# A change to a kernel

A Trainium2 kernel in Tile. Each change is traced through the code before it is run; then its result is given, and at the end why.

## The inputs

From the reference program:

~~~python
kernel_name = 'mk_xattn_ffn_d2_seqx_r4_23f0f0'
~~~

The reference program's inputs, by name, type and shape:

~~~text
x: float32 [2, 1024, 256]
ctx_1024: float32 [2, 64, 256]
L0_xattn_Wq: float32 [256, 512]
L0_xattn_Wk: float32 [256, 512]
L0_xattn_Wv: float32 [256, 512]
L0_xattn_Wo: float32 [512, 256]
L0_xattn_bo: float32 [256]
L0_ffn_W1: float32 [8, 1024, 256]
L0_ffn_b1: float32 [8, 1024]
L0_ffn_W2: float32 [8, 256, 1024]
L0_ffn_b2: float32 [8, 256]
L1_xattn_Wq: float32 [256, 256]
L1_xattn_Wk: float32 [256, 256]
L1_xattn_Wv: float32 [256, 256]
L1_xattn_Wo: float32 [256, 256]
L1_ffn_gamma_x: float32 [256]
L1_ffn_gamma_slot: float32 [256]
L1_ffn_slot_embeds: float32 [8, 128, 256]
L1_ffn_w1: float32 [256, 1024]
L1_ffn_w2: float32 [1024, 256]
~~~

## The kernel

This version passes the check below.

~~~python
from contextlib import ExitStack
import concourse.bass as bass
import concourse.tile as tile
from concourse import mybir
from concourse.bass import ds, ts
from concourse.masks import make_identity
from concourse._compat import with_exitstack
FP = mybir.dt.float32
AF = mybir.ActivationFunctionType
ALU = mybir.AluOpType
AX = mybir.AxisListType
PSUM = bass.MemoryType.PSUM
P = 128
B = 2
S = 1024
D = 256
DC = D // P
NK = 64
QT = 4
QN = QT * P
NQ = B * S // QN
LN_EPS = 1e-5
RMS_EPS = 1e-12
H0, DH0, WIN, KJ = 8, 64, 4, 16
C0 = H0 * DH0 // P
NBW = B * WIN
NG, FF = 8, 1024
OC = FF // P
GN = B * S // NG
H1, DH1 = 16, 16
C1 = H1 * DH1 // P
NPR = 4
NSLOT = 1024
EC = NSLOT // P
ST = S // P
XW = D + 2
@with_exitstack
def tile_kernel(
    ctx: ExitStack,
    tc: tile.TileContext,
    x: bass.AP,
    ctxT: bass.AP,
    peT: bass.AP,
    wq0T: bass.AP,
    wk0: bass.AP,
    wv0: bass.AP,
    wo0: bass.AP,
    bo0: bass.AP,
    w1: bass.AP,
    b1: bass.AP,
    w2T: bass.AP,
    b2: bass.AP,
    wq1T: bass.AP,
    wk1T: bass.AP,
    wv1T: bass.AP,
    wo1T: bass.AP,
    gxT: bass.AP,
    gsT: bass.AP,
    slots_in: bass.AP,
    m1: bass.AP,
    m2: bass.AP,
    out: bass.AP,
):
    nc = tc.nc
    const = ctx.enter_context(tc.tile_pool(name="const", bufs=1))
    stat = ctx.enter_context(tc.tile_pool(name="stat", bufs=4))
    psum = ExitStack()
    ps = [
        psum.enter_context(tc.tile_pool(name=f"ps_{i}", bufs=4, space=PSUM)) for i in range(2)
    ]
    def bank(name, side=0):
        return ps[side].tile([P, 512], FP, tag="bank", name=name)
    ident = const.tile([P, P], FP, name="ident")
    make_identity(nc, ident)
    ones = const.tile([P, P], FP, name="ones")
    nc.gpsimd.memset(ones, 1.0)
    p_half = const.tile([P, QT], FP, name="p_half")
    nc.gpsimd.memset(p_half, 0.5)
    m_half = const.tile([P, QT], FP, name="m_half")
    nc.gpsimd.memset(m_half, -0.5)
    xq = [const.tile([P, QT, D], FP, name=f"x{q}") for q in range(NQ)]
    b1s = const.tile([P, NG, OC], FP, name="b1s")
    gx = const.tile([P, DC], FP, name="gx")
    gs = const.tile([P, DC], FP, name="gs")
    ggx = const.tile([P, DC], FP, name="ggx")
    parity = const.tile([P, 2], FP, name="parity")
    nc.vector.tensor_reduce(
        parity,
        ident.rearrange("p (hp e d) -> p e hp d", e=2, d=DH1),
        AX.XY,
        ALU.add,
    )
    seT = const.tile([P, DC, NSLOT], FP, name="seT")
    def rows(ap, p=P):
        return ap.rearrange("(c p) n -> p c n", p=p)
    def moments(xt, name):
        st = stat.tile([P, QT, 6], FP, tag="bn", name=f"bn_{name}")
        mv = stat.tile([P, QT, 2], FP, tag="mv", name=f"mv_{name}")
        for t in range(QT):
            nc.vector.bn_stats(st[:, t, :], xt[:, t, :])
            nc.vector.bn_aggr(mv[:, t, :], st[:, t, :])
        rstd = stat.tile([P, QT], FP, tag="rstd", name=f"rstd_{name}")
        nc.gpsimd.tensor_scalar(rstd, mv[:, :, 1], LN_EPS, None, ALU.add)
        nc.gpsimd.tensor_tensor(rstd, rstd, m_half, ALU.pow)
        return mv, rstd
    def transposed(src, dst, name, side=0):
        for c in range(DC):
            pt = bank(f"pt_{name}_{c}", side)
            for t in range(QT):
                nc.tensor.transpose(pt[:, ts(t, P)], src[:, t, ts(c, P)], ident)
            nc.any.tensor_copy(dst[:, c, :], pt)
    with (
        tc.tile_pool(name="w1p", bufs=1, side="right") as w1p,
        tc.tile_pool(name="ln", bufs=2, side="right") as lnp,
    ):
        wq1s = w1p.tile([P, DC, D], FP, name="wq1s")
        wk1s = w1p.tile([P, DC, D], FP, name="wk1s")
        wv1s = w1p.tile([P, DC, D], FP, name="wv1s")
        wo1s = w1p.tile([P, DC, D], FP, name="wo1s")
        se = w1p.tile([P, EC, D], FP, name="se")
        ctxd = w1p.tile([P, DC, B, 2, NK], FP, name="ctxd")
        def layernorm(xt, name, side=0):
            mv, rstd = moments(xt, name)
            hn = lnp.tile([P, QT, D], FP, tag="hn", name=f"hn_{name}")
            for t in range(QT):
                nc.vector.tensor_scalar(
                    hn[:, t, :], xt[:, t, :], mv[:, t, 0:1], rstd[:, t : t + 1],
                    ALU.subtract, ALU.mult,
                )
            hT = lnp.tile([P, DC, QN], FP, tag="hT", name=f"hT_{name}")
            transposed(hn, hT, name, side)
            return hT
        with (
            tc.tile_pool(name="wff", bufs=2) as wff,
            tc.tile_pool(name="ffc", bufs=1) as ffc,
        ):
            b2z = ffc.tile([P, NG, D], FP, name="b2z")
            bo_bc = ffc.tile([P, D], FP, name="bo_bc")
            with tc.tile_pool(name="p0", bufs=1) as p0, tc.tile_pool(name="a0", bufs=2) as a0:
                pes = p0.tile([P, DC, NK], FP, name="pes")
                wk0s = p0.tile([P, DC, H0 * DH0], FP, name="wk0s")
                wv0s = p0.tile([P, DC, H0 * DH0], FP, name="wv0s")
                wq0s = p0.tile([P, C0, D], FP, name="wq0s")
                wo0s = p0.tile([P, C0, D], FP, name="wo0s")
                for e in range(2):
                    for b in range(B):
                        nc.scalar.dma_start(
                            out=ctxd[:, :, b, e, :], in_=rows(ctxT)[:, :, ts(b, NK)]
                        )
                nc.scalar.dma_start(out=pes, in_=rows(peT))
                nc.sync.dma_start(out=wk0s, in_=rows(wk0))
                nc.sync.dma_start(out=wq0s, in_=rows(wq0T))
                xr = x.rearrange("(q t p) d -> q p t d", t=QT, p=P)
                nc.sync.dma_start(out=xq[0], in_=xr[0])
                nc.sync.dma_start(out=wv0s, in_=rows(wv0))
                nc.sync.dma_start(out=wo0s, in_=rows(wo0))
                for q in range(1, NQ):
                    nc.sync.dma_start(out=xq[q], in_=xr[q])
                nc.scalar.dma_start(out=bo_bc, in_=bo0.partition_broadcast(P))
                nc.scalar.dma_start(out=b1s, in_=b1.rearrange("g (p c) -> p g c", c=OC))
                nc.gpsimd.memset(b2z, 0.0)
                nc.scalar.dma_start(out=b2z[0:1], in_=b2.unsqueeze(0))
                nc.scalar.dma_start(out=gx, in_=gxT)
                nc.scalar.dma_start(out=gs, in_=gsT)
                hcT = p0.tile([P, DC, B, NK], FP, name="hcT")
                nc.vector.tensor_tensor(
                    hcT,
                    ctxd[:, :, :, 0, :],
                    pes.unsqueeze(2).to_broadcast([P, DC, B, NK]),
                    ALU.add,
                )
                kT = p0.tile([P, C0, P], FP, name="kT")
                vblk = p0.tile([P, C0, NBW, 2, KJ], FP, name="vblk")
                nc.gpsimd.memset(vblk, 0.0)
                pk = bank("pk0")
                for c in range(C0):
                    for dc in range(DC):
                        nc.tensor.matmul(
                            pk[:, ts(c, P)],
                            lhsT=wk0s[:, dc, ts(c, P)],
                            rhs=hcT[:, dc].rearrange("p b j -> p (b j)"),
                            start=(dc == 0),
                            stop=(dc == DC - 1),
                        )
                nc.vector.tensor_copy(kT, pk.rearrange("p (c n) -> p c n", c=C0))
                pv = bank("pv0")
                for c in range(C0):
                    for dc in range(DC):
                        nc.tensor.matmul(
                            pv[:, ts(c, P)],
                            lhsT=wv0s[:, dc, ts(c, P)],
                            rhs=hcT[:, dc].rearrange("p b j -> p (b j)"),
                            start=(dc == 0),
                            stop=(dc == DC - 1),
                        )
                for c in range(C0):
                    for e in range(2):
                        r = slice(e * DH0, (e + 1) * DH0)
                        nc.vector.tensor_copy(
                            vblk[r, c, :, e, :],
                            pv[r, ts(c, P)].rearrange("p (w j) -> p w j", j=KJ),
                        )
                wk = p0.tile([P, DC, NBW, H0 * KJ], FP, name="wk")
                for dc in range(DC):
                    pws = [bank(f"pwk_{dc}_{e}", dc) for e in range(2)]
                    for c in range(C0):
                        for e in range(2):
                            r = slice(e * DH0, (e + 1) * DH0)
                            nc.tensor.matmul(
                                pws[e][:, ts(c, P)],
                                lhsT=wq0s[r, c, ts(dc, P)],
                                rhs=kT[r, c, :],
                                start=True,
                                stop=True,
                            )
                    wkv = wk[:, dc].rearrange("p w (c e j) -> p e c w j", e=2, c=C0)
                    for e in range(2):
                        nc.vector.tensor_copy(
                            wkv[:, e], pws[e].rearrange("p (c w j) -> p c w j", c=C0, j=KJ)
                        )
                vw = p0.tile([P, NBW, D], FP, name="vw")
                for g in range(NBW // 2):
                    pw = bank(f"pvw_{g}", g % 2)
                    for i in range(2):
                        for c in range(C0):
                            nc.tensor.matmul(
                                pw[ds(32 * c, 32), ts(i, D)],
                                lhsT=vblk[:, c, 2 * g + i].rearrange("p e j -> p (e j)"),
                                rhs=wo0s[:, c, :],
                                start=True,
                                stop=True,
                            )
                    nc.any.tensor_copy(
                        vw[:, ts(g, 2), :], pw.rearrange("p (w n) -> p w n", w=2)
                    )
                for q in range(NQ):
                    hT = layernorm(xq[q], f"a0_{q}")
                    nc.gpsimd.tensor_tensor(
                        xq[q], xq[q], bo_bc.unsqueeze(1).to_broadcast([P, QT, D]), ALU.add
                    )
                    psc = bank(f"psc_{q}")
                    for t in range(QT):
                        for dc in range(DC):
                            nc.tensor.matmul(
                                psc[:, ts(t, P)],
                                lhsT=hT[:, dc, ts(t, P)],
                                rhs=wk[:, dc, (q * QT + t) // 2, :],
                                start=(dc == 0),
                                stop=(dc == DC - 1),
                            )
                    NGR = QT * H0
                    pscv = psc.rearrange("p (g j) -> p g j", j=KJ)
                    mx = stat.tile([P, NGR], FP, tag="mx", name=f"mx_{q}")
                    nc.vector.tensor_reduce(mx, pscv, AX.X, ALU.max)
                    e_t = a0.tile([P, NGR, KJ], FP, tag="e_t", name=f"e_{q}")
                    nc.vector.tensor_tensor(
                        e_t, pscv, mx.unsqueeze(2).to_broadcast([P, NGR, KJ]), ALU.subtract
                    )
                    nc.scalar.activation(e_t, e_t, AF.Exp, scale=DH0**-0.5)
                    sm = stat.tile([P, NGR], FP, tag="sm", name=f"sm_{q}")
                    nc.vector.tensor_reduce(sm, e_t, AX.X, ALU.add)
                    nc.vector.reciprocal(sm, sm)
                    at = a0.tile([P, NGR, KJ], FP, tag="at", name=f"at_{q}")
                    nc.vector.tensor_tensor(
                        at, e_t, sm.unsqueeze(2).to_broadcast([P, NGR, KJ]), ALU.mult
                    )
                    atf = at.rearrange("p g j -> p (g j)")
                    pat = bank(f"pat_{q}")
                    for t in range(QT):
                        nc.tensor.transpose(pat[:, ts(t, P)], atf[:, ts(t, P)], ident)
                    atT = a0.tile([P, QN], FP, tag="atT", name=f"atT_{q}")
                    nc.any.tensor_copy(atT, pat)
                    for i in range(2):
                        po = bank(f"po0_{q}_{i}")
                        for k in range(2):
                            t = 2 * i + k
                            nc.tensor.matmul(
                                po[:, ts(k, D)],
                                lhsT=atT[:, ts(t, P)],
                                rhs=vw[:, (q * QT + t) // 2, :],
                                start=True,
                                stop=True,
                            )
                        xi = xq[q][:, ts(i, 2), :]
                        nc.vector.tensor_tensor(
                            xi, xi, po.rearrange("p (t d) -> p t d", t=2), ALU.add
                        )
            mts, bss = [], []
            for g in range(NG):
                w1g = wff.tile([P, OC, D], FP, tag="w1g", name=f"w1g_{g}")
                nc.sync.dma_start(out=w1g, in_=w1[g].rearrange("(p c) n -> p c n", c=OC))
                w2g = wff.tile([P, OC, D], FP, tag="w2g", name=f"w2g_{g}")
                nc.sync.dma_start(out=w2g, in_=w2T[g].rearrange("(p c) n -> p c n", c=OC))
                if g == NG - 1:
                    for t_, s_ in (
                        (wk1s, wk1T), (wv1s, wv1T), (wq1s, wq1T), (wo1s, wo1T),
                        (se, slots_in),
                    ):
                        nc.sync.dma_start(out=t_, in_=rows(s_))
                pm = bank(f"pmt_{g}", 1)
                for hc in range(DC):
                    for oc in range(OC):
                        nc.tensor.matmul(
                            pm[:, ts(hc, D)],
                            lhsT=w1g[:, oc, ts(hc, P)],
                            rhs=w2g[:, oc, :],
                            start=(oc == 0),
                            stop=(oc == OC - 1),
                        )
                mt = ffc.tile([P, DC, D], FP, name=f"mt_{g}")
                nc.any.tensor_copy(mt, pm.rearrange("p (c n) -> p c n", c=DC))
                mts.append(mt)
                acc = b2z[:, g, :]
                for oc in range(OC):
                    nc.vector.scalar_tensor_tensor(
                        acc, w2g[:, oc, :], b1s[:, g, oc : oc + 1], acc, ALU.mult, ALU.add
                    )
                pb = bank(f"pbs_{g}", 1)
                nc.tensor.matmul(pb[:, 0:D], lhsT=ones, rhs=acc, start=True, stop=True)
                bs = ffc.tile([P, D], FP, name=f"bs_{g}")
                nc.any.tensor_copy(bs, pb[:, 0:D])
                bss.append(bs)
            for q in range(NQ):
                hT = layernorm(xq[q], f"f0_{q}")
                for i in range(QN // GN):
                    g = q * (QN // GN) + i
                    xg = xq[q][:, ts(i, 2), :]
                    nc.gpsimd.tensor_tensor(
                        xg, xg, bss[g].unsqueeze(1).to_broadcast([P, 2, D]), ALU.add
                    )
                    po = bank(f"po_{g}")
                    for t in range(2):
                        for dc in range(DC):
                            nc.tensor.matmul(
                                po[:, ts(t, D)],
                                lhsT=hT[:, dc, ds(i * GN + t * P, P)],
                                rhs=mts[g][:, dc, :],
                                start=(dc == 0),
                                stop=(dc == DC - 1),
                            )
                    nc.vector.tensor_tensor(
                        xg, xg, po.rearrange("p (t d) -> p t d", t=2), ALU.add
                    )
        with (
            tc.tile_pool(name="a1c", bufs=1, side="right") as a1c,
            tc.tile_pool(name="a1", bufs=2, side="right") as a1,
        ):
            sq = a1c.tile([P, D], FP, name="sq")
            sn = a1c.tile([P, EC], FP, name="sn")
            p_half8 = a1c.tile([P, EC], FP, name="p_half8")
            nc.gpsimd.memset(p_half8, 0.5)
            for c in range(EC):
                nc.scalar.activation(
                    sq, se[:, c, :], AF.Square, accum_out=sn[:, c : c + 1]
                )
            nc.gpsimd.tensor_tensor(sn, sn, p_half8, ALU.pow)
            nc.vector.tensor_scalar(sn, sn, RMS_EPS, None, ALU.max)
            nc.vector.reciprocal(sn, sn)
            nc.vector.tensor_scalar(sn, sn, float(D) ** 0.5, None, ALU.mult)
            for c in range(EC):
                nc.vector.tensor_scalar(
                    se[:, c, :], se[:, c, :], sn[:, c : c + 1], None, ALU.mult
                )
            nc.vector.tensor_tensor(ggx, gx, gs, ALU.mult)
            for dc in range(DC):
                for h in range(EC // 4):
                    pt = bank(f"pse_{dc}_{h}", 1)
                    for c in range(4):
                        nc.tensor.transpose(pt[:, ts(c, P)], se[:, 4 * h + c, ts(dc, P)], ident)
                    nc.vector.tensor_scalar(
                        seT[:, dc, ts(h, 512)], pt, ggx[:, dc : dc + 1], None, ALU.mult
                    )
            kblk = a1c.tile([P, C1, B, 2, NK], FP, name="kblk")
            pk = bank("pk1", 1)
            for c in range(C1):
                for dc in range(DC):
                    nc.tensor.matmul(
                        pk[:, ts(c, P)],
                        lhsT=wk1s[:, dc, ts(c, P)],
                        rhs=ctxd[:, dc, :, 0, :],
                        start=(dc == 0),
                        stop=(dc == DC - 1),
                    )
            for c in range(C1):
                for e in range(2):
                    nc.vector.tensor_scalar(
                        kblk[:, c, :, e, :],
                        pk[:, ts(c, P)].rearrange("p (b s) -> p b s", b=B),
                        parity[:, e : e + 1],
                        None,
                        ALU.mult,
                    )
            vblk1 = a1c.tile([P, B, H1 // 2, 2, DH1], FP, name="vblk1")
            nc.gpsimd.memset(vblk1, 0.0)
            pv = bank("pv1", 1)
            for b in range(B):
                for dc in range(DC):
                    nc.tensor.matmul(
                        pv[:, ts(b, D)],
                        lhsT=ctxd[:, dc, b].rearrange("p e s -> p (e s)"),
                        rhs=wv1s[:, dc, :],
                        start=(dc == 0),
                        stop=(dc == DC - 1),
                    )
            pvv = pv.rearrange("p (b r e d) -> p b r e d", b=B, e=2, d=DH1)
            for e in range(2):
                r = slice(e * NK, (e + 1) * NK)
                nc.vector.tensor_copy(vblk1[r, :, :, e, :], pvv[r, :, :, e, :])
            vsum = a1c.tile([P, C1, B], FP, name="vsum")
            pvs = bank("pvs", 1)
            for c in range(C1):
                for b in range(B):
                    nc.tensor.matmul(
                        pvs[:, 2 * (c * B + b) : 2 * (c * B + b) + 2],
                        lhsT=vblk1[:, b, ts(c, NPR)].rearrange("p r e d -> p (r e d)"),
                        rhs=ones[:, 0:2],
                        start=True,
                        stop=True,
                    )
            nc.vector.tensor_scalar(
                vsum,
                pvs[:, 0 : 2 * C1 * B].rearrange("p (c b k) -> p c b k", c=C1, k=2)[:, :, :, 0],
                0.5,
                None,
                ALU.mult,
            )
            for q in range(NQ):
                b = q * QN // S
                side = q % 2
                hT = layernorm(xq[q], f"a1_{q}", side)
                qT = a1.tile([P, C1, QN], FP, tag="qT", name=f"qT_{q}")
                for c in range(C1):
                    pq = bank(f"pq_{q}_{c}", side)
                    for dc in range(DC):
                        nc.tensor.matmul(
                            pq,
                            lhsT=wq1s[:, dc, ts(c, P)],
                            rhs=hT[:, dc, :],
                            start=(dc == 0),
                            stop=(dc == DC - 1),
                        )
                    nc.any.tensor_copy(qT[:, c, :], pq)
                oT = a1.tile([P, C1, QN], FP, tag="oT", name=f"oT_{q}")
                for c in range(C1):
                    psgs = [bank(f"psg_{q}_{c}_{j}", side) for j in range(NPR)]
                    for j in range(NPR):
                        r = ds(32 * j, 32)
                        nc.tensor.matmul(
                            psgs[j],
                            lhsT=kblk[r, c, b].rearrange("p e s -> p (e s)"),
                            rhs=qT[r, c, :],
                            start=True,
                            stop=True,
                        )
                    sg = a1.tile([P, NPR, QN], FP, tag="sg", name=f"sg_{q}_{c}", bufs=3)
                    for j in range(NPR):
                        nc.scalar.activation(
                            sg[:, j, :], psgs[j], AF.Tanh, scale=0.5 * DH1**-0.5
                        )
                    po = bank(f"poT_{q}_{c}", side)
                    for j in range(NPR):
                        nc.tensor.matmul(
                            po[ds(32 * j, 32), :],
                            lhsT=vblk1[:, b, NPR * c + j].rearrange("p e d -> p (e d)"),
                            rhs=sg[:, j, :],
                            start=True,
                            stop=True,
                        )
                    nc.vector.tensor_scalar(
                        oT[:, c, :], po, 0.5, vsum[:, c, b : b + 1], ALU.mult, ALU.add
                    )
                for i in range(2):
                    pf = bank(f"pf_{q}_{i}", side)
                    for k in range(2):
                        for c in range(C1):
                            nc.tensor.matmul(
                                pf[:, ts(k, D)],
                                lhsT=oT[:, c, ts(2 * i + k, P)],
                                rhs=wo1s[:, c, :],
                                start=(c == 0),
                                stop=(c == C1 - 1),
                            )
                    xi = xq[q][:, ts(i, 2), :]
                    nc.vector.tensor_tensor(
                        xi, xi, pf.rearrange("p (t d) -> p t d", t=2), ALU.add
                    )
    psum.close()
    ps = [
        ctx.enter_context(
            tc.tile_pool(name=f"pm_{i}", bufs=n, space=PSUM, reuse_waits="tile")
        )
        for i, n in enumerate((3, 3, 2))
    ]
    outr = out.rearrange("(q t p) d -> q p t d", t=QT, p=P)
    QB = NQ // B
    keep = [
        ctx.enter_context(
            tc.tile_pool(name=f"keep_{b}", bufs=1, side=("left", "right")[b], reuse_waits="tile")
        )
        for b in range(B)
    ]
    work = ExitStack()
    mw = work.enter_context(tc.tile_pool(name="mw", bufs=2, reuse_waits="tile"))
    def norm_tokens(q):
        b = q // QB
        mv, rstd = moments(xq[q], f"m_{q}")
        f = stat.tile([P, QT], FP, tag="f", name=f"f_{q}")
        nc.gpsimd.tensor_tensor(f, mv[:, :, 1], p_half, ALU.pow)
        nc.vector.tensor_scalar(f, f, float(D) ** 0.5, None, ALU.mult)
        nc.vector.tensor_tensor(f, f, rstd, ALU.mult)
        nc.vector.tensor_scalar(f, f, RMS_EPS, None, ALU.max)
        nc.vector.reciprocal(f, f)
        nc.vector.tensor_tensor(f, f, rstd, ALU.mult)
        nc.vector.tensor_scalar(f, f, float(D) ** 0.5, None, ALU.mult)
        xh = keep[b].tile([P, QT, XW], FP, name=f"xh_{q}")
        nc.gpsimd.memset(xh[:, :, D:XW], 1.0)
        for t in range(QT):
            nc.vector.tensor_scalar(
                xh[:, t, 0:D], xq[q][:, t, :], mv[:, t, 0:1], f[:, t : t + 1],
                ALU.subtract, ALU.mult,
            )
        xhT = mw.tile([P, DC, QN], FP, tag="xhT", name=f"xhT_{q}")
        transposed(xh, xhT, f"m_{q}", 1)
        return xh, xhT
    def logits(b):
        rmax = mw.tile([P, NSLOT], FP, tag="rmax", name=f"rmax_{b}", bufs=1)
        zc = stat.tile([P, ST], FP, tag="zc", name=f"zc_{b}")
        lgs, xhs, ecTs = [], [], []
        for s in range(ST):
            t = s % QT
            if t == 0:
                xh, xhT = norm_tokens(b * QB + s // QT)
                xhs.append(xh)
            lg = keep[b].tile([P, NSLOT], FP, tag=f"lg_{s}", name=f"lg_{b}_{s}")
            for n in range(NSLOT // 512):
                pl = bank(f"pl_{b}_{s}_{n}", 0)
                for dc in range(DC):
                    nc.tensor.matmul(
                        pl,
                        lhsT=xhT[:, dc, ts(t, P)],
                        rhs=seT[:, dc, ts(n, 512)],
                        start=(dc == 0),
                        stop=(dc == DC - 1),
                    )
                nc.any.tensor_copy(lg[:, ts(n, 512)], pl)
            nm = stat.tile([P, 1], FP, tag="nm", name=f"nm_{b}_{s}")
            nc.vector.tensor_reduce(nm, lg, AX.X, ALU.max, negate=True)
            ec = mw.tile([P, NSLOT], FP, tag="ec", name=f"ec_{b}_{s}")
            nc.scalar.activation(ec, lg, AF.Exp, bias=nm, accum_out=zc[:, s : s + 1])
            if s == 0:
                nc.gpsimd.tensor_copy(rmax, lg)
            else:
                nc.vector.tensor_tensor(rmax, rmax, lg, ALU.max)
            ecT = keep[b].tile([P, EC, P], FP, name=f"ecT_{b}_{s}")
            for c4 in range(EC // 4):
                pe = bank(f"pe_{b}_{s}_{c4}", 1)
                for c in range(4):
                    nc.tensor.transpose(pe[:, ts(c, P)], ec[:, ts(4 * c4 + c, P)], ident)
                nc.any.tensor_copy(
                    ecT[:, ts(c4, 4), :], pe.rearrange("p (c n) -> p c n", c=4)
                )
            lgs.append(lg)
            ecTs.append(ecT)
        nc.vector.reciprocal(zc, zc)
        return lgs, rmax, zc, xhs, ecTs
    def dispatch(b, lgs, rmax):
        mT = stat.tile([P, EC], FP, tag="mT", name=f"mT_{b}")
        for h in range(EC // 4):
            pm = bank(f"pm_{b}_{h}", 2)
            for c in range(4):
                nc.tensor.transpose(pm[:, ts(c, P)], rmax[:, ts(4 * h + c, P)], ident)
            nc.vector.tensor_reduce(
                mT[:, ts(h, 4)], pm.rearrange("p (c n) -> p c n", c=4), AX.X, ALU.max
            )
        dg = mw.tile([P, EC, P], FP, tag="dg", name=f"dg_{b}", bufs=1)
        nc.vector.tensor_tensor(
            dg,
            ident.unsqueeze(1).to_broadcast([P, EC, P]),
            mT.unsqueeze(2).to_broadcast([P, EC, P]),
            ALU.mult,
        )
        dgf = dg.rearrange("p c n -> p (c n)")
        mb = mw.tile([P, NSLOT], FP, tag="mb", name=f"mb_{b}", bufs=1)
        for n in range(NSLOT // 512):
            pb = bank(f"pb_{b}_{n}", 2)
            nc.tensor.matmul(pb, lhsT=ones, rhs=dgf[:, ts(n, 512)], start=True, stop=True)
            nc.any.tensor_copy(mb[:, ts(n, 512)], pb)
        for lg in lgs:
            nc.gpsimd.tensor_tensor(lg, lg, mb, ALU.subtract)
            nc.scalar.activation(lg, lg, AF.Exp)
    def gathered(b, eds, xhs, mx):
        slT = mx.tile([P, DC, NSLOT], FP, tag="slT", name=f"slT_{b}")
        for c2 in range(EC // 2):
            pt = bank(f"pst_{b}_{c2}", 1)
            for k in range(2):
                c = 2 * c2 + k
                pz = bank(f"psl_{b}_{c}", 0)
                for s in range(ST):
                    nc.tensor.matmul(
                        pz[:, 0:XW],
                        lhsT=eds[s][:, ts(c, P)],
                        rhs=xhs[s // QT][:, s % QT, :],
                        start=(s == 0),
                        stop=(s == ST - 1),
                    )
                rz = stat.tile([P, 1], FP, tag="rz", name=f"rz_{b}_{c}")
                nc.vector.reciprocal(rz, pz[:, D : D + 1])
                sl = stat.tile([P, D], FP, tag="sl", name=f"sl_{b}_{c}", bufs=3)
                nc.vector.tensor_scalar(sl, pz[:, 0:D], rz, None, ALU.mult)
                for dc in range(DC):
                    nc.tensor.transpose(
                        pt[:, ds(dc * 2 * P + k * P, P)], sl[:, ts(dc, P)], ident
                    )
            for dc in range(DC):
                nc.vector.tensor_scalar(
                    slT[:, dc, ts(c2, 2 * P)], pt[:, ts(dc, 2 * P)],
                    gx[:, dc : dc + 1], None, ALU.mult,
                )
        return slT
    def expert(b, slT, mx):
        pr = mx.tile([P, EC, D], FP, tag="pr", name=f"pr_{b}")
        for g in range(NSLOT // 512):
            hs = []
            for fc in range(OC):
                ph = bank(f"pmh_{b}_{g}_{fc}", fc % 2)
                for dc in range(DC):
                    nc.tensor.matmul(
                        ph,
                        lhsT=m1s[:, dc, ts(fc, P)],
                        rhs=slT[:, dc, ts(g, 512)],
                        start=(dc == 0),
                        stop=(dc == DC - 1),
                    )
                if fc % 2 == 0:
                    h = keep[b].tile(
                        [P, 2, 512], FP, tag=f"lg_{4 * g + fc // 2}", name=f"mh_{b}_{g}_{fc}"
                    )
                nc.scalar.activation(h[:, fc % 2, :], ph, AF.Gelu)
                hs.append(h[:, fc % 2, :])
            for c2 in range(2):
                pp = bank(f"pp_{b}_{g}_{c2}", 2)
                for k in range(2):
                    for fc in range(OC):
                        nc.tensor.matmul(
                            pp[:, ts(k, D)],
                            lhsT=hs[fc][:, ts(2 * c2 + k, P)],
                            rhs=m2s[:, fc, :],
                            start=(fc == 0),
                            stop=(fc == OC - 1),
                        )
                nc.any.tensor_copy(
                    pr[:, ds(4 * g + 2 * c2, 2), :],
                    pp.rearrange("p (k d) -> p k d", k=2),
                )
        return pr
    def combine(b, zc, ecTs, pr):
        for s in range(ST):
            q, t = b * QB + s // QT, s % QT
            pc = bank(f"pc_{b}_{s}", s % 2)
            for c in range(EC):
                nc.tensor.matmul(
                    pc[:, 0:D],
                    lhsT=ecTs[s][:, c, :],
                    rhs=pr[:, c, :],
                    start=(c == 0),
                    stop=(c == EC - 1),
                )
            nc.vector.scalar_tensor_tensor(
                xq[q][:, t, :], pc[:, 0:D], zc[:, s : s + 1], xq[q][:, t, :],
                ALU.mult, ALU.add,
            )
            nc.sync.dma_start(out=outr[q][:, t, :], in_=xq[q][:, t, :])
    lgs, rmax, zc, xhs, ecTs = ([None] * B for _ in range(5))
    for b in range(B):
        lgs[b], rmax[b], zc[b], xhs[b], ecTs[b] = logits(b)
        dispatch(b, lgs[b], rmax[b])
    work.close()
    mx = ctx.enter_context(tc.tile_pool(name="mx", bufs=1, reuse_waits="tile"))
    m1s = mx.tile([P, DC, FF], FP, name="m1s")
    m2s = mx.tile([P, OC, D], FP, name="m2s")
    nc.sync.dma_start(out=m1s, in_=rows(m1))
    nc.sync.dma_start(out=m2s, in_=rows(m2))
    for b in range(B):
        slT = gathered(b, lgs[b], xhs[b], mx)
        pr = expert(b, slT, mx)
        combine(b, zc[b], ecTs[b], pr)
def kernel(**inputs):
    import numpy as _np
    import concourse.bacc as _bacc
    from concourse.bass_utils import run_bass_kernel_spmd as _run
    a = {k: _np.asarray(v) for k, v in inputs.items()}
    pos = _np.arange(NK, dtype=_np.float32)[:, None]
    denom = _np.power(
        _np.float32(10000.0), 2.0 * _np.arange(D // 2, dtype=_np.float32) / _np.float32(D)
    ).astype(_np.float32)
    ang = (pos / denom).astype(_np.float32)
    pe = _np.zeros((NK, D), dtype=_np.float32)
    pe[:, 0::2] = _np.sin(ang)
    pe[:, 1::2] = _np.cos(ang)
    laid = [
        ("x", a["x"].reshape(B * S, D)),
        ("ctxT", a["ctx_1024"].reshape(B * NK, D).T),
        ("peT", pe.T),
        ("wq0T", a["L0_xattn_Wq"].T),
        ("wk0", a["L0_xattn_Wk"]),
        ("wv0", a["L0_xattn_Wv"]),
        ("wo0", a["L0_xattn_Wo"]),
        ("bo0", a["L0_xattn_bo"]),
        ("w1", a["L0_ffn_W1"]),
        ("b1", a["L0_ffn_b1"]),
        ("w2T", a["L0_ffn_W2"].transpose(0, 2, 1)),
        ("b2", a["L0_ffn_b2"]),
        ("wq1T", a["L1_xattn_Wq"].T),
        ("wk1T", a["L1_xattn_Wk"].T),
        ("wv1T", a["L1_xattn_Wv"].T),
        ("wo1T", a["L1_xattn_Wo"].T),
        ("gxT", a["L1_ffn_gamma_x"].reshape(DC, P).T),
        ("gsT", a["L1_ffn_gamma_slot"].reshape(DC, P).T),
        ("slots", a["L1_ffn_slot_embeds"].reshape(NSLOT, D)),
        ("m1", a["L1_ffn_w1"]),
        ("m2", a["L1_ffn_w2"]),
    ]
    nc = _bacc.Bacc("TRN2", target_bir_lowering=False, num_devices=1)
    arrays, args = {}, []
    for name, v in laid:
        v = _np.ascontiguousarray(v)
        arrays[f"in_{name}_dram"] = v
        args.append(
            nc.dram_tensor(
                f"in_{name}_dram", v.shape, mybir.dt.from_np(v.dtype), kind="ExternalInput"
            ).ap()
        )
    args.append(nc.dram_tensor("out_0_dram", (B * S, D), FP, kind="ExternalOutput").ap())
    with tile.TileContext(nc) as tc:
        tile_kernel(tc, *args)
    r = _run(nc, [arrays], core_ids=[0])
    return r.results[0]["out_0_dram"].reshape(B, S, D)
~~~

## The check

Each version is built for the chip and then run in the instruction-level simulator with its race detector on. The run must end, and the outputs must be finite and agree with the reference within bounds. A version can fail by a data race, a semaphore race, a deadlock, NaN or inf, wrong values, a read of memory that it has not written, or a refusal by the build. The simulator fills memory that was never written with NaN and refuses most reads of bytes that still belong to an earlier tile. Tile gives a tile its slot at its first write; tiles of one tag take their slots in the order in which the code first writes them, while other ready work may be reordered; a deadlock over slots is found when the kernel is built. The race detector takes semaphore waits and drains, with what follows from them, as order. Queue order serves between TensorE's matmuls and transposes, except in the row-tile case below; on another engine it does not order a compute instruction's write after an earlier compute instruction's read, whatever the distance. It also counts as data races, when nothing orders them, two engines on one PSUM bank and 32-partition quadrant, reads included; two matmuls from different row tiles of one tiling mode into one bank and quadrant; and two Pool instructions in which different Q7 cores both read or both write the same 16 partitions, the cores being counted from each operand's start partition. A wait on an engine's compute instruction covers its earlier compute instructions. Most reads of SBUF or PSUM bytes last written under another tensor's name are refused, padding included.

## Change 1, to the kernel above

~~~diff
--- before.py
+++ after.py
@@ -489,7 +489,7 @@
         ctx.enter_context(
             tc.tile_pool(name=f"pm_{i}", bufs=n, space=PSUM, reuse_waits="tile")
         )
-        for i, n in enumerate((3, 3, 2))
+        for i, n in enumerate((4, 2, 2))
     ]
     outr = out.rearrange("(q t p) d -> q p t d", t=QT, p=P)
     QB = NQ // B
@@ -499,10 +499,24 @@
         )
         for b in range(B)
     ]
+    slp = ctx.enter_context(
+        tc.tile_pool(name="slp", bufs=1, side="right", reuse_waits="tile")
+    )
+    dsp = ExitStack()
+    md = dsp.enter_context(tc.tile_pool(name="md", bufs=1, side="right", reuse_waits="tile"))
     work = ExitStack()
     mw = work.enter_context(tc.tile_pool(name="mw", bufs=2, reuse_waits="tile"))
+    ctx.enter_context(tc.manual_schedule())
+    xhs, xhTs = {}, {}
+    lgs = [[None] * ST for _ in range(B)]
+    ecTs = [[None] * ST for _ in range(B)]
+    ecs, rmaxs, zcs, mTs, mbs = {}, {}, {}, {}, {}
+    def copy(engine, dst, src):
+        if engine == 0:
+            nc.scalar.copy(dst, src)
+        else:
+            nc.vector.tensor_copy(dst, src)
     def norm_tokens(q):
-        b = q // QB
         mv, rstd = moments(xq[q], f"m_{q}")
         f = stat.tile([P, QT], FP, tag="f", name=f"f_{q}")
         nc.gpsimd.tensor_tensor(f, mv[:, :, 1], p_half, ALU.pow)
@@ -512,178 +526,230 @@
         nc.vector.reciprocal(f, f)
         nc.vector.tensor_tensor(f, f, rstd, ALU.mult)
         nc.vector.tensor_scalar(f, f, float(D) ** 0.5, None, ALU.mult)
-        xh = keep[b].tile([P, QT, XW], FP, name=f"xh_{q}")
+        xh = keep[q // QB].tile([P, QT, XW], FP, name=f"xh_{q}")
         nc.gpsimd.memset(xh[:, :, D:XW], 1.0)
         for t in range(QT):
             nc.vector.tensor_scalar(
                 xh[:, t, 0:D], xq[q][:, t, :], mv[:, t, 0:1], f[:, t : t + 1],
                 ALU.subtract, ALU.mult,
             )
+        xhs[q] = xh
+    def turn_tokens(q):
         xhT = mw.tile([P, DC, QN], FP, tag="xhT", name=f"xhT_{q}")
-        transposed(xh, xhT, f"m_{q}", 1)
-        return xh, xhT
-    def logits(b):
-        rmax = mw.tile([P, NSLOT], FP, tag="rmax", name=f"rmax_{b}", bufs=1)
-        zc = stat.tile([P, ST], FP, tag="zc", name=f"zc_{b}")
-        lgs, xhs, ecTs = [], [], []
-        for s in range(ST):
-            t = s % QT
-            if t == 0:
-                xh, xhT = norm_tokens(b * QB + s // QT)
-                xhs.append(xh)
-            lg = keep[b].tile([P, NSLOT], FP, tag=f"lg_{s}", name=f"lg_{b}_{s}")
-            for n in range(NSLOT // 512):
-                pl = bank(f"pl_{b}_{s}_{n}", 0)
-                for dc in range(DC):
-                    nc.tensor.matmul(
-                        pl,
-                        lhsT=xhT[:, dc, ts(t, P)],
-                        rhs=seT[:, dc, ts(n, 512)],
-                        start=(dc == 0),
-                        stop=(dc == DC - 1),
-                    )
-                nc.any.tensor_copy(lg[:, ts(n, 512)], pl)
-            nm = stat.tile([P, 1], FP, tag="nm", name=f"nm_{b}_{s}")
-            nc.vector.tensor_reduce(nm, lg, AX.X, ALU.max, negate=True)
-            ec = mw.tile([P, NSLOT], FP, tag="ec", name=f"ec_{b}_{s}")
-            nc.scalar.activation(ec, lg, AF.Exp, bias=nm, accum_out=zc[:, s : s + 1])
-            if s == 0:
-                nc.gpsimd.tensor_copy(rmax, lg)
-            else:
-                nc.vector.tensor_tensor(rmax, rmax, lg, ALU.max)
-            ecT = keep[b].tile([P, EC, P], FP, name=f"ecT_{b}_{s}")
-            for c4 in range(EC // 4):
-                pe = bank(f"pe_{b}_{s}_{c4}", 1)
-                for c in range(4):
-                    nc.tensor.transpose(pe[:, ts(c, P)], ec[:, ts(4 * c4 + c, P)], ident)
-                nc.any.tensor_copy(
-                    ecT[:, ts(c4, 4), :], pe.rearrange("p (c n) -> p c n", c=4)
+        for c in range(DC):
+            pt = bank(f"pt_m_{q}_{c}", 1)
+            for t in range(QT):
+                nc.tensor.transpose(pt[:, ts(t, P)], xhs[q][:, t, ts(c, P)], ident)
+            copy(c, xhT[:, c, :], pt)
+        xhTs[q] = xhT
+    def logits(b, s):
+        q, t = b * QB + s // QT, s % QT
+        if s == 0:
+            zcs[b] = stat.tile([P, ST], FP, tag="zc", name=f"zc_{b}")
+            rmaxs[b] = md.tile([P, NSLOT], FP, tag="rmax", name=f"rmax_{b}")
+        lg = keep[b].tile([P, NSLOT], FP, tag=f"lg_{s}", name=f"lg_{b}_{s}")
+        lgs[b][s] = lg
+        for n in range(NSLOT // 512):
+            pl = bank(f"pl_{b}_{s}_{n}", 0)
+            for dc in range(DC):
+                nc.tensor.matmul(
+                    pl,
+                    lhsT=xhTs[q][:, dc, ts(t, P)],
+                    rhs=seT[:, dc, ts(n, 512)],
+                    start=(dc == 0),
+                    stop=(dc == DC - 1),
                 )
-            lgs.append(lg)
-            ecTs.append(ecT)
-        nc.vector.reciprocal(zc, zc)
-        return lgs, rmax, zc, xhs, ecTs
-    def dispatch(b, lgs, rmax):
+            copy(n, lg[:, ts(n, 512)], pl)
+        nm = stat.tile([P, 1], FP, tag="nm", name=f"nm_{b}_{s}")
+        nc.vector.tensor_reduce(nm, lg, AX.X, ALU.max, negate=True)
+        ec = mw.tile([P, NSLOT], FP, tag="ec", name=f"ec_{b}_{s}", bufs=3)
+        nc.scalar.activation(ec, lg, AF.Exp, bias=nm, accum_out=zcs[b][:, s : s + 1])
+        ecs[b, s] = ec
+        if s > 0:
+            nc.vector.tensor_tensor(
+                rmaxs[b], lgs[b][0] if s == 1 else rmaxs[b], lg, ALU.max
+            )
+    def turn(b, s):
+        ecT = keep[b].tile([P, EC, P], FP, name=f"ecT_{b}_{s}")
+        for c4 in range(EC // 4):
+            pe = bank(f"pe_{b}_{s}_{c4}", 1)
+            for c in range(4):
+                nc.tensor.transpose(pe[:, ts(c, P)], ecs[b, s][:, ts(4 * c4 + c, P)], ident)
+            copy(c4, ecT[:, ts(c4, 4), :], pe.rearrange("p (c n) -> p c n", c=4))
+        ecTs[b][s] = ecT
+    def largest(b):
         mT = stat.tile([P, EC], FP, tag="mT", name=f"mT_{b}")
         for h in range(EC // 4):
             pm = bank(f"pm_{b}_{h}", 2)
             for c in range(4):
-                nc.tensor.transpose(pm[:, ts(c, P)], rmax[:, ts(4 * h + c, P)], ident)
+                nc.tensor.transpose(pm[:, ts(c, P)], rmaxs[b][:, ts(4 * h + c, P)], ident)
             nc.vector.tensor_reduce(
                 mT[:, ts(h, 4)], pm.rearrange("p (c n) -> p c n", c=4), AX.X, ALU.max
             )
-        dg = mw.tile([P, EC, P], FP, tag="dg", name=f"dg_{b}", bufs=1)
+        dg = mw.tile([P, EC, P], FP, tag="ec", name=f"dg_{b}", bufs=3)
         nc.vector.tensor_tensor(
             dg,
             ident.unsqueeze(1).to_broadcast([P, EC, P]),
             mT.unsqueeze(2).to_broadcast([P, EC, P]),
             ALU.mult,
         )
-        dgf = dg.rearrange("p c n -> p (c n)")
-        mb = mw.tile([P, NSLOT], FP, tag="mb", name=f"mb_{b}", bufs=1)
+        mTs[b] = dg
+    def spread(b):
+        dgf = mTs[b].rearrange("p c n -> p (c n)")
+        mb = md.tile([P, NSLOT], FP, tag="mb", name=f"mb_{b}")
         for n in range(NSLOT // 512):
             pb = bank(f"pb_{b}_{n}", 2)
             nc.tensor.matmul(pb, lhsT=ones, rhs=dgf[:, ts(n, 512)], start=True, stop=True)
-            nc.any.tensor_copy(mb[:, ts(n, 512)], pb)
-        for lg in lgs:
-            nc.gpsimd.tensor_tensor(lg, lg, mb, ALU.subtract)
-            nc.scalar.activation(lg, lg, AF.Exp)
-    def gathered(b, eds, xhs, mx):
-        slT = mx.tile([P, DC, NSLOT], FP, tag="slT", name=f"slT_{b}")
-        for c2 in range(EC // 2):
-            pt = bank(f"pst_{b}_{c2}", 1)
-            for k in range(2):
-                c = 2 * c2 + k
-                pz = bank(f"psl_{b}_{c}", 0)
-                for s in range(ST):
-                    nc.tensor.matmul(
-                        pz[:, 0:XW],
-                        lhsT=eds[s][:, ts(c, P)],
-                        rhs=xhs[s // QT][:, s % QT, :],
-                        start=(s == 0),
-                        stop=(s == ST - 1),
-                    )
-                rz = stat.tile([P, 1], FP, tag="rz", name=f"rz_{b}_{c}")
-                nc.vector.reciprocal(rz, pz[:, D : D + 1])
-                sl = stat.tile([P, D], FP, tag="sl", name=f"sl_{b}_{c}", bufs=3)
-                nc.vector.tensor_scalar(sl, pz[:, 0:D], rz, None, ALU.mult)
-                for dc in range(DC):
-                    nc.tensor.transpose(
-                        pt[:, ds(dc * 2 * P + k * P, P)], sl[:, ts(dc, P)], ident
-                    )
+            copy(n, mb[:, ts(n, 512)], pb)
+        mbs[b] = mb
+    def less(b, s):
+        nc.gpsimd.tensor_tensor(lgs[b][s], lgs[b][s], mbs[b], ALU.subtract)
+    def dispatch(b, s):
+        nc.scalar.activation(lgs[b][s], lgs[b][s], AF.Exp)
+    slTs, prs, pts, sls, hss = {}, {}, {}, {}, {}
+    def gather(b, c):
+        pz = bank(f"psl_{b}_{c}", 0)
+        for s in range(ST):
+            nc.tensor.matmul(
+                pz[:, 0:XW],
+                lhsT=lgs[b][s][:, ts(c, P)],
+                rhs=xhs[b * QB + s // QT][:, s % QT, :],
+                start=(s == 0),
+                stop=(s == ST - 1),
+            )
+        rz = stat.tile([P, 1], FP, tag="rz", name=f"rz_{b}_{c}")
+        nc.vector.reciprocal(rz, pz[:, D : D + 1])
+        sl = m12.tile([P, D], FP, tag="sl", name=f"sl_{b}_{c}", bufs=2)
+        nc.vector.tensor_scalar(sl, pz[:, 0:D], rz, None, ALU.mult)
+        sls[c] = sl
+    def turn_slots(b, c):
+        if c % 2 == 0:
+            pts[c // 2] = bank(f"pst_{b}_{c // 2}", 1)
+        pt = pts[c // 2]
+        for dc in range(DC):
+            nc.tensor.transpose(
+                pt[:, ds(dc * 2 * P + (c % 2) * P, P)], sls[c][:, ts(dc, P)], ident
+            )
+        if c % 2:
             for dc in range(DC):
                 nc.vector.tensor_scalar(
-                    slT[:, dc, ts(c2, 2 * P)], pt[:, ts(dc, 2 * P)],
+                    slTs[b][:, dc, ds((c // 2) * 2 * P, 2 * P)], pt[:, ts(dc, 2 * P)],
                     gx[:, dc : dc + 1], None, ALU.mult,
                 )
-        return slT
-    def expert(b, slT, mx):
-        pr = mx.tile([P, EC, D], FP, tag="pr", name=f"pr_{b}")
-        for g in range(NSLOT // 512):
-            hs = []
+    def hidden(b, g, fc):
+        ph = bank(f"pmh_{b}_{g}_{fc}", 0)
+        for dc in range(DC):
+            nc.tensor.matmul(
+                ph,
+                lhsT=m1s[:, dc, ts(fc, P)],
+                rhs=slTs[b][:, dc, ts(g, 512)],
+                start=(dc == 0),
+                stop=(dc == DC - 1),
+            )
+        if fc % 2 == 0:
+            hss[b, g, fc // 2] = keep[b].tile(
+                [P, 2, 512], FP, tag=f"lg_{4 * g + fc // 2}", name=f"mh_{b}_{g}_{fc}"
+            )
+        nc.scalar.activation(hss[b, g, fc // 2][:, fc % 2, :], ph, AF.Gelu)
+    def processed(b, g, c2):
+        pp = bank(f"pp_{b}_{g}_{c2}", 2)
+        for k in range(2):
             for fc in range(OC):
-                ph = bank(f"pmh_{b}_{g}_{fc}", fc % 2)
-                for dc in range(DC):
-                    nc.tensor.matmul(
-                        ph,
-                        lhsT=m1s[:, dc, ts(fc, P)],
-                        rhs=slT[:, dc, ts(g, 512)],
-                        start=(dc == 0),
-                        stop=(dc == DC - 1),
-                    )
-                if fc % 2 == 0:
-                    h = keep[b].tile(
-                        [P, 2, 512], FP, tag=f"lg_{4 * g + fc // 2}", name=f"mh_{b}_{g}_{fc}"
-                    )
-                nc.scalar.activation(h[:, fc % 2, :], ph, AF.Gelu)
-                hs.append(h[:, fc % 2, :])
-            for c2 in range(2):
-                pp = bank(f"pp_{b}_{g}_{c2}", 2)
-                for k in range(2):
-                    for fc in range(OC):
-                        nc.tensor.matmul(
-                            pp[:, ts(k, D)],
-                            lhsT=hs[fc][:, ts(2 * c2 + k, P)],
-                            rhs=m2s[:, fc, :],
-                            start=(fc == 0),
-                            stop=(fc == OC - 1),
-                        )
-                nc.any.tensor_copy(
-                    pr[:, ds(4 * g + 2 * c2, 2), :],
-                    pp.rearrange("p (k d) -> p k d", k=2),
+                nc.tensor.matmul(
+                    pp[:, ts(k, D)],
+                    lhsT=hss[b, g, fc // 2][:, fc % 2, ts(2 * c2 + k, P)],
+                    rhs=m2s[:, fc, :],
+                    start=(fc == 0),
+                    stop=(fc == OC - 1),
                 )
-        return pr
-    def combine(b, zc, ecTs, pr):
-        for s in range(ST):
-            q, t = b * QB + s // QT, s % QT
-            pc = bank(f"pc_{b}_{s}", s % 2)
-            for c in range(EC):
-                nc.tensor.matmul(
-                    pc[:, 0:D],
-                    lhsT=ecTs[s][:, c, :],
-                    rhs=pr[:, c, :],
-                    start=(c == 0),
-                    stop=(c == EC - 1),
-                )
-            nc.vector.scalar_tensor_tensor(
-                xq[q][:, t, :], pc[:, 0:D], zc[:, s : s + 1], xq[q][:, t, :],
-                ALU.mult, ALU.add,
-            )
-            nc.sync.dma_start(out=outr[q][:, t, :], in_=xq[q][:, t, :])
-    lgs, rmax, zc, xhs, ecTs = ([None] * B for _ in range(5))
-    for b in range(B):
-        lgs[b], rmax[b], zc[b], xhs[b], ecTs[b] = logits(b)
-        dispatch(b, lgs[b], rmax[b])
+        nc.vector.tensor_copy(
+            prs[b][:, ds(4 * g + 2 * c2, 2), :], pp.rearrange("p (k d) -> p k d", k=2)
+        )
+    def combine(b, s):
+        q, t = b * QB + s // QT, s % QT
+        pc = bank(f"pc_{b}_{s}", 0)
+        for c in range(EC):
+            nc.tensor.matmul(
+                pc[:, 0:D],
+                lhsT=ecTs[b][s][:, c, :],
+                rhs=prs[b][:, c, :],
+                start=(c == 0),
+                stop=(c == EC - 1),
+            )
+        nc.vector.scalar_tensor_tensor(
+            xq[q][:, t, :], pc[:, 0:D], zcs[b][:, s : s + 1], xq[q][:, t, :],
+            ALU.mult, ALU.add,
+        )
+        nc.sync.dma_start(out=outr[q][:, t, :], in_=xq[q][:, t, :])
+    LAG = 2
+    norm_tokens(0)
+    turn_tokens(0)
+    for u in range(B * ST + LAG):
+        b, s = divmod(u, ST)
+        if u >= LAG:
+            turn(*divmod(u - LAG, ST))
+        if b < B:
+            if s % QT == 1:
+                q = u // QT + 1
+                if q < NQ:
+                    norm_tokens(q)
+            logits(b, s)
+            if s % QT == 2:
+                q = u // QT + 1
+                if q < NQ:
+                    turn_tokens(q)
+        v = u - ST
+        if v == 1:
+            nc.vector.reciprocal(zcs[0], zcs[0])
+            largest(0)
+        if v == 2:
+            spread(0)
+        if 2 <= v < 2 + ST:
+            less(0, v - 2)
+        if 3 <= v < 3 + ST:
+            dispatch(0, v - 3)
+    dispatch(0, ST - 1)
+    nc.vector.reciprocal(zcs[1], zcs[1])
+    largest(1)
+    spread(1)
     work.close()
-    mx = ctx.enter_context(tc.tile_pool(name="mx", bufs=1, reuse_waits="tile"))
-    m1s = mx.tile([P, DC, FF], FP, name="m1s")
-    m2s = mx.tile([P, OC, D], FP, name="m2s")
+    m12 = ctx.enter_context(tc.tile_pool(name="m12", bufs=1, reuse_waits="tile"))
+    m1s = m12.tile([P, DC, FF], FP, name="m1s")
+    m2s = m12.tile([P, OC, D], FP, name="m2s")
     nc.sync.dma_start(out=m1s, in_=rows(m1))
     nc.sync.dma_start(out=m2s, in_=rows(m2))
+    prp = None
     for b in range(B):
-        slT = gathered(b, lgs[b], xhs[b], mx)
-        pr = expert(b, slT, mx)
-        combine(b, zc[b], ecTs[b], pr)
+        slTs[b] = slp.tile([P, DC, NSLOT], FP, tag="slT", name=f"slT_{b}")
+        for c in range(EC):
+            gather(b, c)
+            if c > 0:
+                turn_slots(b, c - 1)
+            if b == 0:
+                less(1, c)
+                if c > 0:
+                    dispatch(1, c - 1)
+        if b == 0:
+            dispatch(1, ST - 1)
+            dsp.close()
+            prp = ctx.enter_context(
+                tc.tile_pool(name="prp", bufs=1, side="right", reuse_waits="tile")
+            )
+        prs[b] = prp.tile([P, EC, D], FP, tag="pr", name=f"pr_{b}")
+        hidden(b, 0, 0)
+        turn_slots(b, EC - 1)
+        for fc in range(1, OC):
+            hidden(b, 0, fc)
+        for fc in range(2):
+            hidden(b, 1, fc)
+        for c2 in range(2):
+            processed(b, 0, c2)
+        for fc in range(2, OC):
+            hidden(b, 1, fc)
+        for c2 in range(2):
+            processed(b, 1, c2)
+        for s in range(ST):
+            combine(b, s)
 def kernel(**inputs):
     import numpy as _np
     import concourse.bacc as _bacc
~~~

### Trace

1. Hunks in order.
   - PSUM pools `pm_0..2` go from 3, 3, 2 to 4, 2, 2 banks.
   - New pools: `slp` (right), `md` (right, closed by `dsp`), then `tc.manual_schedule()`. `copy` replaces every later `nc.any`.
   - `norm_tokens` is split from `turn_tokens` (tag `xhT`, 2 slots).
   - `logits` works on one `s`: `rmax` moves to `md` with one slot, `ec` gets 3 slots, and the Pool copy at `s == 0` is gone.
   - `turn`, `largest` (`dg` under tag `ec`), `spread` (`mb` in `md`), `less` and `dispatch` are separate.
   - `gather`, `turn_slots`, `hidden`, `processed` and `combine` are separate; `sl` leaves `stat` (3 slots) for `m12` (2 slots).
   - A new driver runs with `LAG = 2`, then the expert loop with `prp` in place of `md`.

2. PSUM count: 4 + 2 + 2 = 8 banks of 2 KiB, all there are. Each bank tile holds at most 512 fp32, and `pz[:, 0:XW]` is 258 columns. Closed.

3. SBUF bytes per partition.
   - `const`: 512 + 512 + 32 + 32 + 4·4096 + 256 + 4·32 + 8192 = 26048.
   - `stat`, four slots each: bn 384, mv 128, rstd 128, mx 512, sm 512, f 128, zc 128, nm 128, mT 128, rz 128 = 2304.
   - Each `keep`: 2·4128 + 8·4096 + 8·4096 = 73792; two are 147584. Running sum 175936.
   - `slp` 8192, `md` 8192, `mw` 2·4096 + 3·4096 = 20480. Peak 212800.
   - The Trainium skill's SBUF page gives about 208 KiB usable, which is 212992. It fits with little left; any small builder constants are not printed.
   - Later: 175936 + 8192 + 8192 + `m12` (8192 + 8192 + 2048) = 210752; `prp` only replaces `md`.

   The first phase is the tight one, and on these numbers it fits.

4. Pool stack order. Right holds `keep_1`, `slp`, `md`; `dsp.close()` pops the top, then `prp` opens there. Left holds `const`, `stat`, `keep_0`, `mw`; `work.close()` pops `mw` before `m12`. Last-in first-out holds on both sides.

5. `ec`, three slots. At u = 2: `turn(0,0)` reads ec0, then `logits(0,2)` writes ec2. At u = 3: `turn` frees ec1, and ec3 takes ec0's slot. At u = 9: `turn(0,7)` frees ec7, ec9 is written, then `largest(0)` writes `dg`. Live are ec8, ec9 and `dg`, exactly three. At u = 10: `turn(1,0)` frees ec8, ec10 is written, and `spread(0)` reads `dg`. At u = 11: `turn` frees ec9, and `dg`'s slot is free too, so ec11 and ec12 have their slots. At u = 16 and 17, `turn` empties the rest before `dg_1`. Each reader stands before the write that takes its slot.

6. `xhT`, two slots. `turn_tokens` runs for q = 0 before the loop, then at u = 2, 6 and 10 for q = 1, 2, 3. xhT_2 at u = 6 takes the slot last read at u = 3; xhT_3 at u = 10 takes the one last read at u = 7. `norm_tokens` runs at u = 1, 5 and 9, ahead of each use. Closed.

7. `rmax`, one slot. `rmaxs[1]` is made at u = 8, but its first write is in `logits(1,1)` at u = 9. The last readers of rmax_0 are the transposes in `largest(0)`, under `v == 1`, the same u = 9 but written after `logits(b, s)`. Does the VectorE maximum wait on PE work that waits back on it?
   - TensorE at u = 9: `turn(0,7)`, the pl matmuls, then the eight pm transposes. The transposes need rmax_0, finished by VectorE at u = 7, and two banks of pool 2, unused so far.
   - The pe and pl copies that TensorE needs stand before the rmax_1 maximum on VectorE, and the ScalarE copies do not need it either.
   - So VectorE waits at its queue head, TensorE runs the eight transposes, rmax_0 is released, and VectorE goes on to the maximum, the reciprocal and the pm reductions.

   No cycle exists between the queues. A builder that demanded the whole program in one total order would find the slot still held at that write. The body of `manual_schedule` is left out, so the point stays a risk and not a finding.

8. Missing Pool copy. With `s == 1` the maximum reads `lgs[b][0]` and `lg`, both written by copies to both 512-column halves. Later trips read `rmaxs[b]`, written at `s == 1`. No unwritten byte is read.

9. In-place logits. `less(0, s)` runs at u = 10..17 and `dispatch(0, s)` one trip later, the last after the loop. The maximum, `nm` and `ec` readers of lg_0_* ended by u = 7. `mb_0` is written in `spread(0)` at u = 10, just before `less(0,0)`. `mb_1` comes after the loop, past `less(0,7)`. For b = 1, `less(1,c)` covers 0..7 and `dispatch(1, ST - 1)` completes it; `gather(1, ·)` comes afterwards. Pool operands all start at partition 0, so each Q7 core keeps its own 16 partitions.

10. `sl` and `pst`. gather(0), gather(1), turn_slots(0), gather(2): sl2 takes sl0's slot after its reader. `turn_slots(6)` opens the last pst bank; `hidden(b,0,0)` then uses only pool 0, and reads slT columns 0..511, written by turn_slots(1) and turn_slots(3). `turn_slots(7)` fills columns 768..1023 before `hidden(b,1,·)`. Values are complete at each read.

11. Reused slots in the expert phase. `mh` under `lg_0` is written after all `gather(b, ·)` reads. `processed(b,0,·)` reads hss[b,0,0..3], and hidden(b,1,0..1) writes `lg_4`, a different tag. `slT_1` follows all `hidden(0,·)`; `pr_1` follows `combine(0,·)`. `pr_0` over the `md` bytes follows every `less(1,·)` and the transposes of `rmax_1`. m1s and m2s over `mw` follow `spread(1)`, the last reader of `dg_1`. Each order agrees with program order.

12. Operands and indices. `nc.scalar.copy` reads PSUM and writes fp32 SBUF; Pool touches SBUF only. `divmod(u - LAG, ST)` ends at (1,7). `v - 2` and `v - 3` stay within 0..7. Two pp groups share a bank, but the group for k = 0 ends before k = 1 starts, so clearing the written bits, as the Trainium skill's PSUM page describes, loses nothing. `zcs[0]` and `zcs[1]` are inverted once each, after their eight accumulator writes.

13. Weighing. No race, wrong value or unwritten read was found. Two risks remain: the small SBUF margin and, foremost, rmax_1's first write ahead of rmax_0's last readers in one slot. The latter closes on the queues through `largest(0)`, whose transposes need only rmax_0 and free pool-2 banks. The forecast is a pass, with a build-time slot deadlock as the chief alternative.

Verdict before the run: it passes the check (chance of passing: 60 in 100).

### Result

The version passed the check.

## Why change 1 passed

A near version deadlocked:

~~~text
DeadlockException: Deadlock detected!
Tile ec_1_2_1867 (needed by I-1868, InstActivation from kernel.py::566) is waiting for a slot of tag 'ec' of pool 'mw' (bufs=3); all of that tag's slots are held by dg_0_1854, ec_1_0_1771, ec_1_1_1824.
Tile pe_1_0_1_1890 (needed by I-1891, InstMatmult from kernel.py::577) is waiting for a slot of tag 'bank' of pool 'pm_1' (bufs=2); all of that tag's slots are held by pe_1_0_0_1884, pt_m_3_0_1871.
If the tiles on a line above must be live at the same time, raise bufs= for their tag or give some of them another tag.
  line 800, in kernel: with tile.TileContext(nc) as tc:
~~~

From that version to this one:

~~~diff
--- before.py
+++ after.py
@@ -687,4 +687,6 @@
     for u in range(B * ST + LAG):
         b, s = divmod(u, ST)
+        if u >= LAG:
+            turn(*divmod(u - LAG, ST))
         if b < B:
             if s % QT == 1:
@@ -697,6 +699,4 @@
                 if q < NQ:
                     turn_tokens(q)
-        if u >= LAG:
-            turn(*divmod(u - LAG, ST))
         v = u - ST
         if v == 1:
~~~

The tightest point is tag `ec` of `mw`, three slots, in trip u = 10. After u = 9, `ec_1_0`, `ec_1_1` and `dg_0` hold all three. `logits(1,2)` then needs a slot for `ec_1_2`, while `spread(0)`, the reader that frees `dg_0`, is written later in the same trip. What keeps it right is `turn(*divmod(u - LAG, ST))` at the head of the trip: `turn(1,0)` reads `ec_1_0` and frees its slot before the Exp that writes `ec_1_2`.

The near version has that call after `logits` and `turn_tokens`. Its message names exactly those three holders, with the Activation for `ec_1_2` waiting. `turn(1,0)` cannot finish: `pe_1_0_1` waits for a `pm_1` bank, both held by `pt_m_3_0` and `pe_1_0_0`. In `copy(c, ...)` and `copy(c4, ...)` index 0 means `nc.scalar.copy`, so both releases are written on ScalarE behind the waiting Exp. The message does not print this last link; it is likely, taking each engine to keep its written order under `manual_schedule()`.

The deciding rule, from the message and the code: a slot's releasing reader must not be queued behind the write that waits for that slot, nor need a PSUM bank whose freeing copy is queued behind it.

On a chip. No chip run of this version is shown, and a pass in the simulator leaves that open.

The trace in hindsight. Step 5 decided it: it counted `ec8`, `ec9` and `dg` as exactly three and placed `turn(1,0)` before `ec10`. It did not follow the `pm_1` banks or the ScalarE copies, which likely close the cycle when the call is moved. Step 7 and the last step put the foremost risk at `rmax`, one slot; neither run shows trouble there. Step 7 left the body of `manual_schedule` open; the result settles that this order builds. It also settles the small margin of step 3, whose sums recount correctly. One clause of step 1 was false: it says that `copy` replaces every later `nc.any`, but in `processed` the `nc.any.tensor_copy` became `nc.vector.tensor_copy` directly; the verdict does not rest on it.

To carry over. When one tag's slots are shared with another tile in a hand-ordered software pipeline, count the live tiles at the trip where both meet, and check that neither the releasing reader nor the copies that free its PSUM banks are queued behind the instruction that waits for the slot.
